# A change to a kernel

A Trainium2 kernel in raw Bass. Each change is traced through the code before it is run; then its result is given, and at the end why.

## The inputs

From the reference program:

~~~python
kernel_name = 'mk_conv_attn_hybrid_d2_conv_nhwc256_r2_672dbb'
~~~

The reference program's inputs, by name, type and shape:

~~~text
x: float32 [4, 32, 32, 128]
L0_conv_v_w: float32 [128, 256]
L0_conv_v_b: float32 [256]
L0_conv_qd_w: float32 [128, 144]
L0_conv_qd_b: float32 [144]
L0_conv_qs_w: float32 [128, 72]
L0_conv_qw_w: float32 [128, 72]
L0_conv_qw_b: float32 [72]
L0_conv_out_w: float32 [256, 128]
L0_conv_out_b: float32 [128]
L0_conv_prior: float32 [1, 1, 1, 1, 9, 2]
L0_conv_dscale: float32 [1, 1, 1, 8, 1, 1]
L1_attn_W_x: float32 [256, 128]
L1_attn_b_x: float32 [256]
L1_attn_W_slice: float32 [32, 32]
L1_attn_b_slice: float32 [32]
L1_attn_W_temp: float32 [1, 32]
L1_attn_b_temp: float32 [1]
L1_attn_W_out: float32 [128, 256]
L1_attn_b_out: float32 [128]
L1_ffn_Wr: float32 [128, 8]
L1_ffn_br: float32 [8]
L1_ffn_ln_g: float32 [8, 128]
L1_ffn_ln_b: float32 [8, 128]
L1_ffn_W1: float32 [8, 128, 512]
L1_ffn_b1: float32 [8, 512]
L1_ffn_W2: float32 [8, 512, 128]
L1_ffn_b2: float32 [8, 128]
~~~

## The kernel

This version passes the check below. Parts that the changes do not touch are left out, as marked.

~~~python
from contextlib import ExitStack
from collections import namedtuple
import concourse.bass as bass
from concourse import mybir
F32 = mybir.dt.float32
BF16 = mybir.dt.bfloat16
I32 = mybir.dt.int32
U32 = mybir.dt.uint32
ALU = mybir.AluOpType
ACT = mybir.ActivationFunctionType
AX = mybir.AxisListType.X
P = 128
B, HH, WW, C = 4, 32, 32, 128
N = HH * WW
NT = N // P
TILES = B * NT
G, GC, K = 8, 32, 9
NI, NA = 2, 4
NU, NV = 2, 2
AK = NA * K
GRID = 32
NJ = 2
BATCHES, SETS = 4, 32
QS = SETS // (2 * NJ)
CHUNK = SETS // 2
PARTS = 3
LROWS = PARTS * SETS + 1
IMAGES_GROUPS = B * G
LAST = IMAGES_GROUPS * BATCHES
COLS = 4 * G * K
QN = COLS * NT // 4
MAX_SCALE = 6.0
GN_GROUP = 4
HG, S, DH = 4, 32, 32
LOG_NEG_LOG_EPS = 2.625792
EPS = 1e-5
E, HID = 8, 512
HJ = HID // P
EJ = E * HJ
TOP = 2
ROWS = TOP * NT + E - 1
TURNS = (ROWS + 3) // 4
CHUNKS = (0, 8, 16, ROWS)
RING = 4
TAIL_RING = RING + 8
ATTENTION = 23
# ... lines 47 to 57 stand in the diff
SORT_SLOT, SORT_SLOTS = 29, 8
ROW_SLOT = 37
TURN_ROWS_SLOT = 40
TILE_SLOT = 46
PICK_SLOT, PICK_SLOTS = 1, 8
ADD_SLOT = 10
EVENTS = """
constants_made small_constants conv_weights_loaded weights_loaded x_first_loaded x_rest_loaded
grid_chain conv_consts weights_turned ffn_turned turned_copied ln_cols_copied setup_done own_wait
x_transposed x_copied out_bias_added gn_chain channel_stats group_mean spread group_var group_std normalised
differenced columns_summed columns_biased sigmoid_done position_chain edge_chain split_chain parts_ready weights_ready
rows_turned rows_copied values_stored parts_stored rows_stored
# ... lines 70 to 95 left out
def conv_attn_moe(nc, t_in, out):
    x_d = t_in["x"].rearrange("b h w c -> (b h w) c").rearrange("(b t p) c -> b p t c", t=NT, p=P)
    out_d = out.rearrange("b h w c -> (b h w) c").rearrange("(b t p) c -> b p t c", t=NT, p=P)
    with ExitStack() as ctx:
# ... lines 100 to 107 left out
        parts_dram = nc.dram_tensor("position_parts", [B, PARTS, P, G * 2 * P], BF16, kind="Internal").ap()
# ... lines 109 to 113 left out
        gn_avg = sb("gn_avg", [P, P])
        head_mask = sb("head_mask", [P, P])
        head_pick = sb("head_pick", [P, P])
# ... lines 117 to 119 left out
        vbias = sb("vbias", [P, G * GC])
        prior_b = sb("prior_b", [P, K, 2])
# ... lines 122 to 143 left out
        pos = sb("pos", [P, 2, NT * K])
        row_i = sb("row_i", [P, 2], I32)
# ... lines 146 to 148 left out
        count = sb("count", [P, GRID])
# ... lines 150 to 154 left out
        spread_b = sb("spread_b", [P, SETS, GRID], BF16)
        x_tok = sb("x_tok", [P, TILES, C])
        lp = sb("lp", [P, 2, BATCHES, 2, P], BF16)
        rw = sb("rw", [P, 2, NU, P])
        vd = sb("vd", [P, 2, GRID, GC])
        xr = sb("xr", [P, SETS, GRID])
        yr = sb("yr", [P, 3, CHUNK, GRID])
        ysb = sb("ysb", [P, 2, SETS, NU, GRID])
        xsb = sb("xsb", [P, 2, SETS, GRID, NV])
        asb = sb("asb", [P, GRID, NI, 2 * BATCHES, QS * NV])
        osp = sb("osp", [P, NT, P])
        REGION = 11776
        region = sb("region", [P, REGION])
        at = [0]
        def part(n):
            at[0] += n
            assert at[0] <= REGION, at[0]
            return region[:, at[0] - n:at[0]]
        xnorm = part(N)
        xdiff = part(N)
# ... lines 175 to 181 stand in the diff
        place_flat = part(G * 2 * P)
        place = place_flat.rearrange("p (g d n) -> p g d n", g=G, d=2)
        turn_flat = part(G * NU * P)
        turn_in = turn_flat.rearrange("p (g u n) -> p g u n", g=G, u=NU)
        stage = part(8 * P)
        wx_raw = stage[:, 0:2 * P].rearrange("p (h c) -> p h c", h=2)
        wout_raw = stage[:, 2 * P:4 * P]
        ws_raw = stage[:, 4 * P:5 * P]
# ... lines 190 to 195 stand in the diff
        pos_i = early[:, 4 * G * K:6 * G * K].bitcast(I32).rearrange("p (d n) -> p d n", d=2)
        grid_i = early[:, 6 * G * K:6 * G * K + GRID].bitcast(I32)
        spread_f = early[:, N:2 * N].rearrange("p (s q) -> p s q", s=SETS)
        at[0] = 0
        tn_tok = part(NT * C).rearrange("p (t c) -> p t c", t=NT)
        tnT = part(N)
        xpT = part(2 * N).rearrange("p (h n) -> p h n", h=2)
        xp_tok = part(NT * 256).rearrange("p (t c) -> p t c", t=NT)
        eT = part(2 * N).rearrange("p (h n) -> p h n", h=2)
        e_tok = part(NT * 256).rearrange("p (t c) -> p t c", t=NT)
        temp_sb = part(512)
# ... lines 207 to 222 left out
        tail_ring = asb[:, :, :, :, :].rearrange("p x i n m -> p (x i n m)")\
# ... lines 224 to 254 left out
        scale_col = sb("scale_col", [P, ROWS])
        shift_col = sb("shift_col", [P, ROWS])
        b1_col = sb("b1_col", [P, ROWS, HJ])
        g_w = sb("g_w", [P, TOP, NT])
        picked = sb("picked", [P, TOP * NT, C])
        rl = sb("rl", [P, NT, E])
        top_v = sb("top_v", [P, NT, 8])
        top_i = sb("top_i", [P, NT, 8], U32)
        top_f = sb("top_f", [P, NT, 2])
        g_d = sb("g_d", [P, NT])
        g_e = sb("g_e", [P, NT])
# ... lines 266 to 272 stand in the diff
            return ps[:, bank:bank + 2, :].rearrange("p a n -> p (a n)")
        def image(b):
            return x_tok[:, b * NT:(b + 1) * NT, :]
        def bank_of(b, use):
            return 6 if b < B - 1 else (6, 4, 2, 0)[use % 4]
        def hidden_bank(b, i):
            return 6 if b < B - 1 else i % 4
        def expert_bank(b, i):
            return 7 if b < B - 1 else 4 + i % 2
        def ring_of(b, i):
            size = RING if b < B - 1 else TAIL_RING
            r = i % size
            woven = (B - 1) * len(range(r, ROWS, RING)) if r < RING else 0
            return r, (b * len(range(r, ROWS, RING)) if b < B - 1 else woven) + i // size + 1
        def ring_part(r, w):
            return ring[:, r, w, :] if r < RING else tail_ring[:, r - RING, w, :]
# ... lines 289 to 294 stand in the diff
            eng.sem_inc(s.own_wait, 1)
        block = ctx.enter_context(nc.Block())
        loads = {"conv": 0, "rest": 0}
        @block.sync
        def _(sp):
            def load(dst, src, which="rest"):
                loads[which] += 1
                sp.dma_start(dst, src).then_inc(s.weights_loaded if which == "rest" else s.conv_weights_loaded, 16)
            def bc(ap, n, rows=P):
                return ap.rearrange("(o n) -> o n", o=1).broadcast_to([rows, n])
            def load_conv_weights():
                nk = G * K
                load(wd_raw, t_in["L0_conv_qd_w"], "conv")
                load(wq[:, 2 * nk:3 * nk], t_in["L0_conv_qs_w"], "conv")
                load(wq[:, 3 * nk:4 * nk], t_in["L0_conv_qw_w"], "conv")
                load(wv[:, :], t_in["L0_conv_v_w"], "conv")
                load(bd_raw, bc(t_in["L0_conv_qd_b"], 2 * nk), "conv")
                load(prior_b[:, :, :].rearrange("p k d -> p (k d)"),
                     bc(t_in["L0_conv_prior"].rearrange("a b c d k x -> (a b c d k x)"), 2 * K), "conv")
                load(dscale_b[:, :], bc(t_in["L0_conv_dscale"].rearrange("a b c g k x -> (a b c g k x)"), G), "conv")
                load(qbias[:, 3 * nk:4 * nk], bc(t_in["L0_conv_qw_b"], nk), "conv")
                load(outb_b[:, :], bc(t_in["L0_conv_out_b"], C), "conv")
# ... lines 317 to 323 stand in the diff
                load(wout_raw, t_in["L1_attn_W_out"])
                for h in range(HG):
                    load(ws_raw[h * S:(h + 1) * S, :].rearrange("p (j d) -> p j d", j=HG),
                         t_in["L1_attn_W_slice"].rearrange("g (o d) -> g o d", o=1).broadcast_to([S, HG, DH]))
                load(lng, t_in["L1_ffn_ln_g"])
                load(lnb, t_in["L1_ffn_ln_b"])
                load(b1_raw, t_in["L1_ffn_b1"].rearrange("e (j p) -> (e j) p", p=P))
                load(boutb_b[:, :], bc(t_in["L1_attn_b_out"], C))
                load(bx_b[:, :], bc(t_in["L1_attn_b_x"], 256))
                with nc.allow_non_contiguous_dma(reason="bias columns of a few hundred numbers"):
                    load(bx_col[:, :], t_in["L1_attn_b_x"].rearrange("(h p) -> p h", p=P))
# ... lines 335 to 338 left out
                load(wr[:, :], t_in["L1_ffn_Wr"])
                load(br_b[:, :], bc(t_in["L1_ffn_br"], E))
                load(b2[:, :], t_in["L1_ffn_b2"])
                sp.wait_ge(s.sort_consts, 5)
                sp.dma_start(sorted_dram.rearrange("(i p) c -> p i c", p=P),
                             zeros[:, :].rearrange("p (o c) -> p o c", o=1).broadcast_to([P, ROWS, C]))\
                  .then_inc(s.rows_zeroed, 16)
            def store_values(b):
                sp.wait_ge(s.columns_biased, NT * (b + 1))
                for g in range(G):
                    sp.dma_start(values_dram[b][g].rearrange("(t p) c -> p t c", p=P),
# ... lines 350 to 360 stand in the diff
                if ig >= 2:
                    sp.wait_ge(s.dy_summed, 2 * BATCHES * (ig - 1))
                for r in range(PARTS):
# ... lines 364 to 369 stand in the diff
                    sp.wait_ge(s.y_ready, 2 * NU * BATCHES * (ig - 1))
                sp.dma_start(rw[:, ig % 2, :, :].rearrange("p u n -> p (u n)"),
                             rows_dram[b][:, g * NU * P:(g + 1) * NU * P]).then_inc(rows_loaded[ig % 2], 16)
                if g == 0:
                    sp.wait_ge(s.values_stored, 16 * G * (b + 1))
                if ig >= 2:
                    sp.wait_ge(s.out_summed, ig - 1)
                for j in range(4):
                    sp.dma_start(vd[j * GRID:(j + 1) * GRID, ig % 2, :, :].rearrange("p x c -> p (x c)"),
                                 values_dram[b][g].rearrange("(y x) c -> y (x c)", x=GRID))\
                      .then_inc(values_loaded[ig % 2], 16)
            def store_image(b):
                sp.wait_ge(s.rows_added, TOP * NT * (b + 1))
                sp.dma_start(out_d[b], image(b)).then_inc(s.image_stored, 16)
            def load_weights(b, i):
                r, fills = ring_of(b, i)
                if i == 0:
                    sp.wait_ge(s.tiles_ready, b + 1)
                if i >= (RING if b < B - 1 else TAIL_RING):
                    sp.wait_ge(s.expert_summed, ROWS * b + i - (RING if b < B - 1 else TAIL_RING) + 1)
                elif b:
                    sp.wait_ge(s.expert_summed, ROWS * b)
                if r == RING:
                    sp.wait_ge(s.out_summed, IMAGES_GROUPS)
                e = sp.value_load(owner_no[0:1, i:i + 1], min_val=0, max_val=E - 1)
                sp.dma_start(ring_part(r, 0), t_in["L1_ffn_W1"][bass.ds(e, 1), :, :].rearrange("e d h -> d (e h)"))\
                  .then_inc(ring_loaded[r], 16)
                sp.dma_start(ring_part(r, 1).rearrange("p (j d) -> p j d", j=HJ),
                             t_in["L1_ffn_W2"][bass.ds(e, 1), :, :].rearrange("e (j p) d -> p (e j) d", p=P))\
                  .then_inc(ring_loaded[r], 16)
            def load_rows(b):
                sp.wait_ge(s.rows_sorted, 16 * TOP * NT * (b + 1))
                for q in range(3):
                    sp.dma_start(rows_in[:, CHUNKS[q]:CHUNKS[q + 1], :],
                                 sorted_dram.rearrange("(i p) c -> p i c", p=P)[:, CHUNKS[q]:CHUNKS[q + 1], :])\
                      .then_inc(tiles_loaded[q], 16)
            def store_rows_out(b, q):
                sp.wait_ge(s.expert_copied, ROWS * b + CHUNKS[q + 1])
                if b:
                    sp.wait_ge(s.rows_picked, 16 * TOP * NT * b)
                sp.dma_start(expert_dram.rearrange("(i p) c -> p i c", p=P)[:, CHUNKS[q]:CHUNKS[q + 1], :],
# ... lines 411 to 417 left out
                for i in tile_of(slot):
                    if i and i - 1 + RING < ROWS:
                        load_weights(b, i - 1 + RING)
                    for q in range(3):
                        if i == CHUNKS[q + 1]:
                            store_rows_out(b, q)
            sp.dma_start(image(0), x_d[0]).then_inc(s.x_first_loaded, 16)
            load_conv_weights()
            for b in range(1, B):
                sp.dma_start(image(b), x_d[b]).then_inc(s.x_rest_loaded, 16)
# ... lines 428 to 439 stand in the diff
                            if step == 11:
                                store_values(image_no)
                            elif step == 12:
                                store_parts(image_no)
                            else:
                                store_rows(image_no)
                else:
                    for slot in range(g * GROUP_SLOTS, (g + 1) * GROUP_SLOTS):
                        side(b - 1, slot)
                if b >= 2 and g == 2:
# ... lines 450 to 453 left out
            store_image(B - 2)
            for i in range(ROWS + 1):
                if i and i - 1 + TAIL_RING < ROWS:
                    load_weights(B - 1, i - 1 + TAIL_RING)
                for q in range(3):
                    if i == CHUNKS[q + 1]:
                        store_rows_out(B - 1, q)
            store_image(B - 1)
            sp.wait_ge(s.image_stored, 16 * B)
        @block.gpsimd
# ... lines 464 to 479 stand in the diff
                v = m[:, :].rearrange("p (a c) -> p a c", c=size)
                pl.affine_select(out=v, in_=v, compare_op=ALU.is_ge, fill=0.0, base=0,
                                 pattern=[[-size, P // size], [0, size]], channel_multiplier=1)\
                  .then_inc(s.constants_made, 1)
                pl.wait_ge(s.constants_made, done + 1)
# ... lines 485 to 502 stand in the diff
            pl.memset(zeros[:, :], 0.0).then_inc(s.sort_consts, 1)
            pl.memset(ones[:, :], 1.0).then_inc(s.sort_consts, 1)
            pl.memset(earlier[:, :], 1.0).then_inc(s.sort_consts, 1)
            pl.memset(marks[:, :, :], 0.0).then_inc(s.sort_consts, 1)
            pl.memset(reached[:, :, :], 0.0).then_inc(s.sort_consts, 1)
            pl.wait_ge(s.sort_consts, 3)
            pl.affine_select(out=earlier[:, :], in_=earlier[:, :], compare_op=ALU.is_gt, fill=0.0, base=0,
                             pattern=[[1, P]], channel_multiplier=-1).then_inc(s.sort_consts, 1)
            def sort_rows(b, m):
                c, t = m // NT, m % NT
# ... lines 513 to 537 left out
            for k in range(2 * LAST):
# ... lines 539 to 545 left out
                first = beta * SETS + pair * CHUNK
                for u in range(NU):
                    pl.tensor_tensor(ysb[:, n % 2, pair * CHUNK:(pair + 1) * CHUNK, u, :], yr[:, k % 3, :, :],
                                     rw[:, ig % 2, u, first:first + CHUNK].rearrange("p (s o) -> p s o", o=1)
                                     .broadcast_to([P, CHUNK, GRID]), ALU.mult).then_inc(s.y_ready, 1)
# ... lines 551 to 560 left out
        def _(pe):
            def prepare(b, step):
# ... lines 563 to 569 left out
                elif step == 2:
                    pe.wait_ge(s.channel_stats, b + 1)
                    pe.matmul(ps[:, 6, 0:1], gn_avg[:, :], gn_mv[:, 0:1], start=True, stop=True)\
                      .then_inc(s.group_mean, 1)
                elif step == 3:
                    pe.wait_ge(s.spread, b + 1)
                    pe.matmul(ps[:, 7, 0:1], gn_avg[:, :], gn_spread[:, :], start=True, stop=True)\
# ... lines 577 to 611 left out
            def distances(k):
                n, half = k // 2, k % 2
                ig, beta = n // BATCHES, n % BATCHES
                if beta == 0 and half == 0:
                    pe.wait_ge(parts_loaded[ig % 2], 16 * PARTS * (ig // 2 + 1))
                for d, bank, taken, done in ((0, X_BANK, s.x_taken, s.dx_summed), (1, Y_BANK, s.y_taken, s.dy_summed)):
                    if k:
                        pe.wait_ge(taken, k)
                    pe.matmul(ps[:, bank, :], lp[0:LROWS, ig % 2, beta, d, :],
                              spread_b[0:LROWS, half * CHUNK:(half + 1) * CHUNK, :].rearrange("p s q -> p (s q)"),
                              start=True, stop=True).then_inc(done, 1)
            def products(n, pair):
                for q in range(QS):
                    for j in range(NJ):
                        col = (pair * QS + q) * NJ + j
                        for i in range(NI):
                            rows = slice(64 * i, 64 * i + AK)
                            o = ps[64 * j:64 * j + 64, 2 * pair + i, :].rearrange("p (x m) -> p x m", x=GRID)
# ... lines 630 to 634 left out
            def contract(ig):
                pe.wait_ge(values_loaded[ig % 2], 16 * 4 * (ig // 2 + 1))
                pe.wait_ge(s.a_taken, 2 * BATCHES * (ig + 1))
                xs = GRID // 4
                for k in range(xs):
                    for j in range(4):
                        rows = slice(32 * j, 32 * j + 32)
                        for jc in range(4):
                            x = jc * xs + k
                            last = pe.matmul(ps[32 * jc:32 * jc + 32, j, 0:256], vd[rows, ig % 2, x, :],
                                             asb[rows, x, :, :, :].rearrange("p i n m -> p (i n m)"),
# ... lines 646 to 652 left out
            def attend(b, k):
# ... lines 654 to 681 left out
                elif k in (6, 7):
                    half = k - 6
                    if woven:
                        if half:
# ... lines 686 to 688 left out
                    for t in range(4):
                        last = pe.matmul(ps[:, bank_of(b, 4 + half) + t // 2, (t % 2) * 256:(t % 2 + 1) * 256],
                                         tnT[:, (4 * half + t) * P:(4 * half + t + 1) * P], wxT[:, :],
                                         start=True, stop=True)
                    last.then_inc(s.xp_summed, 1)
                elif k in (8, 9, 10, 11):
# ... lines 695 to 707 left out
                    pe.matmul(ps[:, bank + 1, :], head_pick[32 * i:32 * i + 32, :], rtemp[32 * i:32 * i + 32, :],
# ... lines 709 to 816 left out
                    finish(b, i - 1)
            def side(b, slot):
                if b:
                    for k in attention_pieces(slot):
                        attend(b - 1, k)
                    for q in turn_of(slot):
                        turn_rows(b - 1, q)
                    for i in tile_of(slot):
                        tile(b - 1, i)
                    return
                for image_no, step in prep_steps(PE_PREP, slot):
# ... lines 828 to 837 stand in the diff
            for n in range(LAST):
                ig, beta = n // BATCHES, n % BATCHES
                for pair in range(2):
                    k = 2 * n + pair
                    if k + 3 < 2 * LAST:
                        distances(k + 3)
                    if ig and beta == 0 and pair:
                        project(ig - 1)
                    side(ig // G, ig % G * GROUP_SLOTS + 2 * beta + pair)
                    pe.wait_ge(s.x_ready, NV * (k + 1))
                    pe.wait_ge(s.y_ready, NU * (k + 1))
# ... lines 849 to 853 left out
                        pe.wait_ge(s.conv_added, ig)
                    products(n, pair)
                if beta == BATCHES - 1:
                    side(ig // G, (ig % G + 1) * GROUP_SLOTS - 1)
                    contract(ig)
            project(IMAGES_GROUPS - 1)
            for k in range(ATTENTION):
                attend(B - 1, k)
            for q in range(TURNS):
                turn_rows(B - 1, q)
            for i in range(ROWS + 1):
# ... lines 865 to 871 stand in the diff
                    if b:
                        act.wait_ge(s.parts_stored, 16 * b)
                    act.activation(xnorm, two(6), ACT.Copy).then_inc(s.x_copied, 1)
                elif step == 3:
                    act.wait_ge(s.group_var, b + 1)
                    act.activation(gn_std[:, :], ps[:, 7, 0:1], ACT.Sqrt, bias=eps_col[:, :]).then_inc(s.group_std, 1)
                elif step == 12:
                    act.wait_ge(s.columns_biased, NT * (b + 1))
                    scale = q_flat[:, 2 * QN:3 * QN]
                    act.activation(scale, scale, ACT.Sigmoid).then_inc(s.sigmoid_done, 1)
                elif step >= 13:
# ... lines 883 to 896 left out
            def take_x(k):
# ... lines 898 to 900 left out
                half = k % 2
                act.activation(xr[:, half * CHUNK:(half + 1) * CHUNK, :].rearrange("p s q -> p (s q)"), ps[:, X_BANK, :],
# ... lines 903 to 911 left out
            def spread_out(ig):
                act.wait_ge(s.out_summed, ig + 1)
                act.wait_ge(s.projected, ig)
                for m in range(4):
                    act.activation(osp.rearrange("p (i u v) (s j) -> p i u v j s", u=NU, v=NV, j=NJ)
                                   [:, :, m % 2, :, m // 2, :],
                                   ps[:, m, 0:256].rearrange("p (i s v) -> p i v s", i=NI, v=NV),
# ... lines 919 to 983 left out
            def side(b, slot):
# ... lines 985 to 991 left out
                for image_no, step in prep_steps(ACT_PREP, slot):
# ... lines 993 to 995 left out
            for _, step in ACT_PREP:
# ... lines 997 to 1013 left out
                attend(B - 1, k)
            for i in range(ROWS):
                gelu(B - 1, i)
        @block.vector
        def _(dve):
            def chain(sem, ins, value):
                ins.then_inc(sem, 1)
                dve.wait_ge(sem, value)
            def along(a, n):
                return a.rearrange("p (m o) -> p m o", o=1).broadcast_to([P, a.shape[1], n])
            def across(a, n):
# ... lines 1025 to 1031 stand in the diff
                chain(s.small_constants, dve.tensor_scalar(pos_i[:, 1, :], pos_i[:, 1, :], 5, None,
                                                           ALU.logical_shift_right), 3)
                dve.tensor_copy(row_f[:, :], row_i[:, 1:2])
                chain(s.small_constants, dve.tensor_copy(pos[:, :, :], pos_i), 4)
                dve.tensor_scalar(third[:, 0:1], row_f[:, :], float(2 * K), None, ALU.is_ge)
                chain(s.small_constants, dve.tensor_scalar(third[:, 1:2], row_f[:, :], float(3 * K), None, ALU.is_ge), 5)
                chain(s.small_constants, dve.tensor_tensor(third[:, 0:1], third[:, 1:2], third[:, 0:1], ALU.subtract), 6)
                chain(s.small_constants, dve.scalar_tensor_tensor(pick[:, 1:2], row_f[:, :], float(K), third[:, 0:1],
# ... lines 1040 to 1051 stand in the diff
                nk = G * K
                dve.wait_ge(s.conv_weights_loaded, 16 * loads["conv"])
                dve.tensor_copy(wq[:, 0:2 * nk].rearrange("p (d m) -> p d m", d=2),
                                wd_raw.rearrange("p (m d) -> p d m", d=2)).then_inc(s.conv_consts, 1)
                for d in range(2):
                    last = dve.tensor_tensor(
                        qbias[:, d * nk:(d + 1) * nk].rearrange("p (g k) -> p g k", g=G),
                        bd_raw.rearrange("p (g k d) -> p d g k", g=G, d=2)[:, d, :, :],
                        prior_b[:, :, d].rearrange("p (o k) -> p o k", o=1).broadcast_to([P, G, K]), ALU.add)
                last.then_inc(s.conv_consts, 1)
                chain(s.conv_consts, dve.tensor_copy(
                    qbias[:, 2 * nk:3 * nk].rearrange("p (g k) -> p g k", g=G),
                    dscale_b[:, :].rearrange("p (g o) -> p g o", o=1).broadcast_to([P, G, K])), 3)
            def prepare(b, step):
# ... lines 1066 to 1074 left out
                elif step == 2:
# ... lines 1076 to 1078 left out
                    chain(s.gn_chain, dve.tensor_tensor(gn_diff[:, :], gn_mv[:, 0:1], ps[:, 6, 0:1], ALU.subtract),
# ... lines 1080 to 1082 left out
                elif step == 3:
                    dve.wait_ge(s.group_std, b + 1)
                    chain(s.gn_chain, dve.reciprocal(gn_r[:, :], gn_std[:, :]), 4 * b + 4)
                    chain(s.normalised, dve.tensor_scalar(xnorm, xnorm, gn_mean[:, :], gn_r[:, :],
                                                          ALU.subtract, ALU.mult), b + 1)
# ... lines 1088 to 1090 left out
                    chain(s.differenced, dve.tensor_tensor(row_diff[:, WW:N], xnorm[:, WW:N], xnorm[:, 0:N - WW],
                                                           ALU.subtract), 2 * b + 1)
                elif step == 15:
# ... lines 1094 to 1096 left out
                    dve.tensor_tensor(xd[:, :, 1:WW], rd[:, :, 1:WW], rd[:, :, 0:WW - 1], ALU.subtract)\
# ... lines 1098 to 1101 left out
                elif 4 <= step < 12:
# ... lines 1103 to 1112 left out
                    if t == 0:
                        dve.tensor_tensor(v_sb[:, t, :], ps[:, bank + 1, 0:G * GC], vbias[:, :], ALU.add)\
# ... lines 1115 to 1122 left out
                    edge_weights(b)
            part_of = lambda q: q_all[:, q, :, :, :, :].rearrange("p g i a k -> p g i (a k)")
            def find_places(b):
                q2 = q_flat[:, 0:2 * QN].rearrange("p (d n) -> p d n", d=2)
                sig = q_flat[:, 2 * QN:3 * QN]
                dve.wait_ge(s.sigmoid_done, b + 1)
                chain(s.position_chain, dve.scalar_tensor_tensor(
                    q2, q2, MAX_SCALE, sig.rearrange("p (o n) -> p o n", o=1).broadcast_to([P, 2, QN]),
                    ALU.mult, ALU.mult), 3 * b + 1)
                for d in range(2):
                    v = q_flat[:, d * QN:(d + 1) * QN].rearrange("p (g m) -> p g m", g=G)
# ... lines 1134 to 1153 stand in the diff
                sig = q_flat[:, 2 * QN:3 * QN]
                w = q_flat[:, 3 * QN:4 * QN]
                for d in range(2):
                    chain(s.edge_chain, dve.tensor_scalar(sig, q_flat[:, d * QN:(d + 1) * QN], -1.0, float(WW),
                                                          ALU.mult, ALU.add), 5 * b + 3 * d + 1)
                    chain(s.edge_chain, dve.tensor_scalar(sig, sig, 0.0, 1.0, ALU.max, ALU.min), 5 * b + 3 * d + 2)
                    if d == 0:
                        chain(s.edge_chain, dve.tensor_tensor(w, w, sig, ALU.mult), 5 * b + 3)
                for u in range(NU):
                    half = slice(u * NV * K, (u + 1) * NV * K)
                    last = dve.tensor_tensor(turn_in[:, :, u, :].rearrange("p g (i n) -> p g i n", i=NI)[:, :, :, half],
                                             part_of(3)[:, :, :, half], part_of(2)[:, :, :, half], ALU.mult)
                last.then_inc(s.weights_ready, 1)
            def turn_weights():
                dve.wait_ge(s.ln_cols_copied, 4)
                dve.tensor_tensor(ws_bd[:, :], ws_bd[:, :], head_mask[:, :], ALU.mult)
                dve.wait_ge(s.weights_loaded, 16 * loads["rest"])
                dve.tensor_scalar(wt_bd[:, :], head_mask[:, :], wt_col[:, :], None, ALU.mult)
                dve.tensor_scalar(bslice_col[:, :], bslice_raw[:, :], -LOG_NEG_LOG_EPS, None, ALU.add)\
                   .then_inc(s.setup_done, 1)
            def take_y(k):
                dve.wait_ge(s.dy_summed, k + 1)
                if k >= 3:
                    dve.wait_ge(s.y_ready, NU * (k - 2))
                dve.tensor_scalar(yr[:, k % 3, :, :].rearrange("p s q -> p (s q)"), ps[:, Y_BANK, :], 0.0, 1.0,
                                  ALU.max, ALU.min).then_inc(s.y_taken, 1)
            def take(n, pair):
                ig, beta = n // BATCHES, n % BATCHES
# ... lines 1182 to 1187 stand in the diff
            def conv_add(ig):
                b = ig // G
                dve.wait_ge(s.projected, ig + 1)
                dve.wait_ge(s.conv_added, ig)
                dve.wait_ge(s.out_bias_added, B if b else 1)
                dve.tensor_tensor(image(b), image(b), two(2).rearrange("p (t c) -> p t c", t=NT), ALU.add)\
                   .then_inc(s.conv_added, 1)
            def attend(b, k):
                img = image(b)
                one = lambda t: x_tok[:, b * NT + t, :]
                if k == 0:
# ... lines 1199 to 1207 left out
                elif k == 1:
                    dve.wait_ge(s.values_stored, 16 * G * B)
                    dve.wait_ge(s.parts_stored, 16 * B)
# ... lines 1211 to 1215 left out
                    for t in range(NT):
                        last = dve.tensor_scalar(tn_tok[:, t, :], one(t), f_mv[:, t, 0:1], f_r[:, t:t + 1],
                                                 ALU.subtract, ALU.mult)
# ... lines 1219 to 1229 left out
                elif k in (6, 7):
                    half = k - 6
                    dve.wait_ge(s.xp_summed, 2 * b + half + 1)
                    dve.tensor_tensor(xp_tok[:, 4 * half:4 * half + 4, :],
                                      two(bank_of(b, 4 + half)).rearrange("p (t c) -> p t c", t=4),
                                      bx_b[:, :].rearrange("p (o c) -> p o c", o=1).broadcast_to([P, 4, 256]),
                                      ALU.add).then_inc(s.xp_copied, 1)
                elif k in (8, 9, 10, 11):
# ... lines 1238 to 1240 left out
                    half = eT[:, h, c * 512:(c + 1) * 512]
                    dve.tensor_tensor(half, half, ps[:, bank_of(b, 6 + i) + 1, :], ALU.mult).then_inc(s.logits_done, 1)
# ... lines 1243 to 1256 left out
                elif k == 14:
                    dve.wait_ge(s.slice_sums, b + 1)
                    dve.tensor_tensor(bdE, ps[:, bank_of(b, 12), 0:256].rearrange("p (h n) -> p h n", h=2),
                                      head_mask[:, :].rearrange("p (o n) -> p o n", o=1).broadcast_to([P, 2, P]),
# ... lines 1261 to 1275 left out
                elif k == 17:
                    dve.wait_ge(s.en_std1, b + 1)
                    chain(s.en_chain, dve.reciprocal(norms[:, :, 1], f_sd[:, :]), 4 * b + 2)
                    for t in range(NT):
                        last = dve.tensor_scalar(tn_tok[:, t, :], one(t), norms[:, t, 0:1], norms[:, t, 1:2],
                                                 ALU.subtract, ALU.mult)
# ... lines 1282 to 1290 left out
                elif k == 18:
                    dve.wait_ge(s.en_std2, b + 1)
                    chain(s.en_ready, dve.reciprocal(norms[:, :, 3], f_sd[:, :]), b + 1)
                    for t in range(NT):
                        last = dve.tensor_scalar(xn_tok[:, t, :], tn_tok[:, t, :], norms[:, t, 2:3], norms[:, t, 3:4],
                                                 ALU.subtract, ALU.mult)
# ... lines 1297 to 1306 left out
            def pick_experts(b):
# ... lines 1308 to 1319 left out
                dve.tensor_tensor(g_d[:, :], top_v[:, :, 1], top_v[:, :, 0], ALU.subtract)\
# ... lines 1321 to 1364 left out
            def find_columns(b):
                CC = 5
                chain(s.own_chain, dve.tensor_tensor(owner, reached[:, :, 0:E], reached[:, :, 1:E + 1],
                                                     ALU.subtract), CC * b + 1)
# ... lines 1369 to 1404 left out
            def side(b, slot):
# ... lines 1406 to 1408 left out
                    for q in turn_of(slot):
                        scale_rows(b - 1, q)
                    for i in tile_of(slot):
                        if i:
                            copy_rows(b - 1, i - 1)
                    if b >= 2:
                        for m in share_of(slot, ADD_SLOT, PICK_SLOTS, TOP * NT):
                            add_rows(b - 2, m)
                    return
                for image_no, step in prep_steps(DVE_PREP, slot):
                    prepare(image_no, step)
# ... lines 1420 to 1428 stand in the diff
                ig, beta = n // BATCHES, n % BATCHES
                for pair in range(2):
                    k = 2 * n + pair
                    if k + 3 < 2 * LAST:
                        take_y(k + 3)
                    if beta == 0 and pair == 1 and ig:
                        conv_add(ig - 1)
                    side(ig // G, ig % G * GROUP_SLOTS + 2 * beta + pair)
                    take(n, pair)
                if beta == BATCHES - 1:
# ... lines 1439 to 1467 left out
~~~

## The check

Each version is built for the chip and then run in the instruction-level simulator with its race detector on. The run must end, and the outputs must be finite and agree with the reference within bounds. A version can fail by a data race, a semaphore race, a deadlock, NaN or inf, wrong values, a read of memory that it has not written, or a refusal by the build. The simulator fills memory that was never written with NaN and refuses most reads of bytes that still belong to an earlier tile. The race detector takes semaphore waits and drains, with what follows from them, as order. Queue order serves between TensorE's matmuls and transposes, except in the row-tile case below; on another engine it does not order a compute instruction's write after an earlier compute instruction's read, whatever the distance. It also counts as data races, when nothing orders them, two engines on one PSUM bank and 32-partition quadrant, reads included; two matmuls from different row tiles of one tiling mode into one bank and quadrant; and two Pool instructions in which different Q7 cores both read or both write the same 16 partitions, the cores being counted from each operand's start partition. A wait on an engine's compute instruction covers its earlier compute instructions. Most reads of SBUF or PSUM bytes last written under another tensor's name are refused, padding included.

## Change 1, to the kernel above

~~~diff
--- before.py
+++ after.py
@@ -47,11 +47,11 @@
 GROUP_SLOTS = 2 * BATCHES + 1
 SLOTS = G * GROUP_SLOTS
 PREP_SLOTS = 23
-PE_PREP = ((0, 0), (3, 2), (4, 3)) + tuple((7 + t, 4 + t) for t in range(NT)) + ((21, 13), (22, 14))
-ACT_PREP = ((0, 0), (4, 3), (15, 12), (21, 13), (22, 14))
+PE_PREP = ((0, 0), (3, 2), (4, 3)) + tuple((7 + t, 4 + t) for t in range(NT)) + ((20, 13), (21, 14))
+ACT_PREP = ((0, 0), (4, 3), (15, 12), (20, 13), (21, 14))
 DVE_PREP = (((1, 1), (3, 2), (5, 3), (6, 15)) + tuple((7 + t, 4 + t) for t in range(NT))
-            + ((15, 16), (16, 12), (17, 17), (18, 18), (19, 19)))
-SP_PREP = ((14, 11), (18, 12), (22, 14))
+            + ((15, 16), (16, 12), (17, 19), (18, 17), (19, 18)))
+SP_PREP = ((14, 11), (19, 12), (21, 14))
 TURN_SLOT, BIAS_SLOT = PREP_SLOTS * (B - 1), PREP_SLOTS * (B - 1) + 2
 ATTENTION_SLOTS = (2, 3, 5, 6, 7, 8, 10, 11, 12, 13, 14, 15, 17, 18, 19, 20, 21, 22, 23, 24, 27, 29, 30)
 WEIGHT_SLOT = 28
@@ -175,7 +175,7 @@
         v_flat = part(NT * G * GC)
         v_sb = v_flat.rearrange("p (t m) -> p t m", t=NT)
         row_diff = v_flat[:, 0:N]
-        parts = region[:, 0:PARTS * G * P].bitcast(BF16).rearrange("p (r n) -> p r n", r=PARTS)
+        parts_late = region[:, 0:PARTS * G * P].bitcast(BF16).rearrange("p (r n) -> p r n", r=PARTS)
         q_flat = part(COLS * NT)
         q_all = q_flat.rearrange("p (q g i a k) -> p q g i a k", q=4, g=G, i=NI, a=NA)
         rowstage = q_flat[:, 0:G * NU * P].rearrange("p (g n) -> p g n", g=G)
@@ -190,6 +190,8 @@
         lng = stage[0:E, 5 * P:6 * P]
         lnb = stage[0:E, 6 * P:7 * P]
         b1_raw = stage[0:EJ, 7 * P:8 * P]
+        parts_early = asb[:, 16:28, :, :, :].rearrange("p x i n m -> p (x i n m)").bitcast(BF16)\
+            .rearrange("p (r n) -> p r n", r=PARTS)
         early = asb[:, 0:8, :, :, :].rearrange("p x i n m -> p (x i n m)")
         wd_raw = early[:, 0:2 * G * K]
         bd_raw = early[:, 2 * G * K:4 * G * K]
@@ -266,7 +268,7 @@
         g_den = sb("g_den", [P, NT])
         ps = ctx.enter_context(nc.psum_tensor("ps", [P, 8, 512], F32))
         X_BANK, Y_BANK = 4, 5
-        VB_CLEAR = 10
+        EARLY_CLEAR = 9
         def pcol(bank, t):
             return ps[:, bank + t // 4, (t % 4) * P:(t % 4 + 1) * P]
         def two(bank):
@@ -289,6 +291,10 @@
         ring_loaded = (s.ring_0, s.ring_1, s.ring_2, s.ring_3, s.ring_4, s.ring_5, s.ring_6, s.ring_7, s.ring_8,
                        s.ring_9, s.ring_10, s.ring_11)
         tiles_loaded = (s.tiles_loaded_0, s.tiles_loaded_1, s.tiles_loaded_2)
+        def parts_of(b):
+            return parts_late if b else parts_early
+        def used(flat):
+            return flat.rearrange("p (m n) -> p m n", n=P // NI)[:, :, 0:AK]
         def prep_bank(b, t):
             return 6 if b else 6 - 2 * (t % 2)
         def own_wait(eng):
@@ -317,7 +323,7 @@
                 for j in range(4):
                     load(outw[j * GC:(j + 1) * GC, :, :],
                          t_in["L0_conv_out_w"].rearrange("(g c) o -> c g o", g=G), "conv")
-                sp.wait_ge(s.constants_made, VB_CLEAR)
+                sp.wait_ge(s.constants_made, EARLY_CLEAR)
                 load(vbias[0:1, :], bc(t_in["L0_conv_v_b"], G * GC, 1), "conv")
             def load_other_weights():
                 load(wx_raw, t_in["L1_attn_W_x"].rearrange("(h p) c -> p h c", p=P))
@@ -350,11 +356,11 @@
                                  v_sb[:, :, g * GC:(g + 1) * GC]).then_inc(s.values_stored, 16)
             def store_parts(b):
                 sp.wait_ge(s.parts_ready, b + 1)
-                sp.dma_start(parts_dram[b].rearrange("r p n -> p r n"), parts).then_inc(s.parts_stored, 16)
+                sp.dma_start(parts_dram[b].rearrange("r p n -> p r n"), parts_of(b)).then_inc(s.parts_stored, 16)
             def store_rows(b):
                 sp.wait_ge(s.rows_copied, 2 * (b + 1))
                 sp.dma_start(rows_dram[b], rowstage.rearrange("p g n -> p (g n)")).then_inc(s.rows_stored, 16)
-            def load_group(ig):
+            def load_places(ig):
                 b, g = ig // G, ig % G
                 if g == 0:
                     sp.wait_ge(s.parts_stored, 16 * (b + 1))
@@ -364,6 +370,8 @@
                     sp.dma_start(lp[r * SETS:(r + 1) * SETS, ig % 2, :, :, :].rearrange("p b d n -> p b (d n)"),
                                  parts_dram[b][r].rearrange("(b p) (g n) -> g p b n", b=BATCHES, g=G)[g])\
                       .then_inc(parts_loaded[ig % 2], 16)
+            def load_weights_values(ig):
+                b, g = ig // G, ig % G
                 if g == 0:
                     sp.wait_ge(s.rows_stored, 16 * (b + 1))
                 if ig >= 2:
@@ -428,12 +436,14 @@
             load_other_weights()
             store_values(0)
             store_parts(0)
+            load_places(0)
             store_rows(0)
-            load_group(0)
+            load_weights_values(0)
             for ig in range(IMAGES_GROUPS):
                 b, g = ig // G, ig % G
                 if ig + 1 < IMAGES_GROUPS:
-                    load_group(ig + 1)
+                    load_places(ig + 1)
+                    load_weights_values(ig + 1)
                 if b == 0:
                     for slot in range(g * GROUP_SLOTS, (g + 1) * GROUP_SLOTS):
                         for image_no, step in prep_steps(SP_PREP, slot):
@@ -464,16 +474,7 @@
         def _(pl):
             pl.memset(ident[:, :], 0.0).then_inc(s.constants_made, 1)
             pl.memset(gn_avg[:, :], 1.0 / GN_GROUP).then_inc(s.constants_made, 1)
-            pl.memset(head_mask[:, :], 1.0).then_inc(s.constants_made, 1)
-            pl.memset(head_pick[:, :], 0.0).then_inc(s.constants_made, 1)
-            pl.memset(vbias[:, :], 0.0).then_inc(s.constants_made, 1)
-            pl.memset(spread_f, 0.0).then_inc(s.constants_made, 1)
-            pl.iota(pos_i.rearrange("p d (t k) -> p (d t) k", t=NT), pattern=[[0, 2], [P, NT], [0, K]], base=0,
-                    channel_multiplier=1).then_inc(s.constants_made, 1)
-            pl.iota(row_i[:, :], pattern=[[0, 2]], base=0, channel_multiplier=1).then_inc(s.constants_made, 1)
-            pl.iota(grid_i, pattern=[[1, GRID]], base=0, channel_multiplier=0).then_inc(s.constants_made, 1)
-            pl.memset(lp[:, :, :, :, :].rearrange("p r b d n -> p (r b d n)"), 1.0).then_inc(s.constants_made, 1)
-            pl.wait_ge(s.constants_made, VB_CLEAR)
+            pl.wait_ge(s.constants_made, 2)
             pl.affine_select(out=ident[:, :], in_=ident[:, :], compare_op=ALU.not_equal, fill=1.0, base=0,
                              pattern=[[-1, P]], channel_multiplier=1).then_inc(s.constants_made, 1)
             def block_diagonal(m, size, done):
@@ -485,18 +486,28 @@
                 pl.affine_select(out=v, in_=v, compare_op=ALU.is_ge, fill=0.0, base=size - 1,
                                  pattern=[[size, P // size], [0, size]], channel_multiplier=-1)\
                   .then_inc(s.constants_made, 1)
-            block_diagonal(gn_avg, GN_GROUP, 11)
+            block_diagonal(gn_avg, GN_GROUP, 3)
+            pl.iota(pos_i.rearrange("p d (t k) -> p (d t) k", t=NT), pattern=[[0, 2], [P, NT], [0, K]], base=0,
+                    channel_multiplier=1).then_inc(s.constants_made, 1)
+            pl.iota(row_i[:, :], pattern=[[0, 2]], base=0, channel_multiplier=1).then_inc(s.constants_made, 1)
+            pl.iota(grid_i, pattern=[[1, GRID]], base=0, channel_multiplier=0).then_inc(s.constants_made, 1)
+            pl.memset(vbias[:, :], 0.0).then_inc(s.constants_made, 1)
+            pl.memset(spread_f, 0.0).then_inc(s.constants_made, 1)
+            for r in range(PARTS):
+                pl.wait_ge(s.constants_made, 10 + r)
+                pl.affine_select(out=spread_f, in_=spread_f, compare_op=ALU.not_equal, fill=1.0, base=-SETS * r,
+                                 pattern=[[-1, SETS], [0, GRID]], channel_multiplier=1).then_inc(s.constants_made, 1)
             pl.memset(place_flat, 0.0).then_inc(s.constants_made, 1)
             pl.memset(turn_flat, 0.0).then_inc(s.constants_made, 1)
-            for r in range(PARTS):
-                if r:
-                    pl.wait_ge(s.constants_made, 15 + r)
-                pl.affine_select(out=spread_f, in_=spread_f, compare_op=ALU.not_equal, fill=1.0, base=-SETS * r,
-                                 pattern=[[-1, SETS], [0, GRID]], channel_multiplier=1).then_inc(s.constants_made, 1)
-            block_diagonal(head_mask, DH, 18)
+            pl.memset(parts_early.rearrange("p r n -> p (r n)"), 0.0).then_inc(s.constants_made, 1)
+            pl.memset(lp[:, :, :, :, :].rearrange("p r b d n -> p (r b d n)"), 1.0).then_inc(s.constants_made, 1)
+            pl.memset(head_mask[:, :], 1.0).then_inc(s.constants_made, 1)
+            pl.memset(head_pick[:, :], 0.0).then_inc(s.constants_made, 1)
+            pl.wait_ge(s.constants_made, 19)
+            block_diagonal(head_mask, DH, 19)
             for q in range(4):
                 if q:
-                    pl.wait_ge(s.constants_made, 20 + q)
+                    pl.wait_ge(s.constants_made, 21 + q)
                 v = head_pick[:, :].rearrange("p (j g) -> p j g", g=S)
                 pl.affine_select(out=v, in_=v, compare_op=ALU.not_equal, fill=1.0, base=-32 * q,
                                  pattern=[[-S // HG, HG], [0, S]], channel_multiplier=1).then_inc(s.constants_made, 1)
@@ -828,10 +839,10 @@
                     prepare(image_no, step)
                 if slot == TURN_SLOT:
                     turn_weights()
-            pe.wait_ge(s.constants_made, 13)
+            pe.wait_ge(s.constants_made, 5)
             for _, step in PE_PREP:
                 prepare(0, step)
-            pe.wait_ge(s.constants_made, 24)
+            pe.wait_ge(s.constants_made, 25)
             pe.wait_ge(s.grid_chain, 2)
             for k in range(3):
                 distances(k)
@@ -865,7 +876,7 @@
                 tile(B - 1, i)
         @block.scalar
         def _(act):
-            act.wait_ge(s.small_constants, 9)
+            act.wait_ge(s.small_constants, 8)
             def prepare(b, step):
                 if step == 0:
                     act.wait_ge(s.x_transposed, b + 1)
@@ -1025,7 +1036,7 @@
                 return a.rearrange("p (o m) -> p o m", o=1).broadcast_to([P, n, a.shape[1]])
             def small_constants():
                 dve.memset(eps_col[:, :], EPS).then_inc(s.small_constants, 1)
-                dve.wait_ge(s.constants_made, 18)
+                dve.wait_ge(s.constants_made, 8)
                 dve.tensor_copy(count[:, :], grid_i).then_inc(s.small_constants, 1)
                 dve.tensor_scalar(row_i[:, 1:2], row_i[:, 0:1], 63, None, ALU.bitwise_and)
                 dve.tensor_scalar(pos_i[:, 0, :], pos_i[:, 0, :], WW - 1, None, ALU.bitwise_and)
@@ -1040,12 +1051,15 @@
                                                                   ALU.is_ge, ALU.add), 7)
                 dve.tensor_scalar(pick[:, 0:1], pick[:, 1:2], -1.0, 1.0, ALU.mult, ALU.add)\
                    .then_inc(s.small_constants, 1)
+            def spread_constants():
+                dve.wait_ge(s.constants_made, 13)
                 last = PARTS * SETS
                 chain(s.small_constants, dve.tensor_scalar(
                     spread_f[last:last + 1, :, :],
                     grid_i[last:last + 1, :].rearrange("p (o q) -> p o q", o=1).broadcast_to([1, SETS, GRID]),
                     -1.0, 1.0, ALU.mult, ALU.add), 9)
                 dve.tensor_copy(spread_b[:, :, :], spread_f).then_inc(s.grid_chain, 2)
+                dve.wait_ge(s.constants_made, 19)
                 dve.tensor_scalar(full_tiles[:, :], count[:, 0:E], float(P), None, ALU.mult)
                 dve.tensor_tensor(before_e[:, :, :], along(count[:, 0:E], E), across(count[:, 0:E], E), ALU.is_gt)
             def conv_constants():
@@ -1134,20 +1148,24 @@
                     last = dve.tensor_tensor(v, v, pos[:, d, :].rearrange("p (o m) -> p o m", o=1)
                                              .broadcast_to([P, G, NT * K]), ALU.add)
                 chain(s.position_chain, last, 3 * b + 2)
+                if b == 0:
+                    dve.wait_ge(s.constants_made, 17)
                 for d in range(2):
                     last = dve.tensor_scalar(place[:, :, d, :].rearrange("p g (i n) -> p g i n", i=NI)[:, :, :, 0:AK],
                                              part_of(d), -2.0, WW - 1.0, ALU.max, ALU.min)
                 chain(s.position_chain, last, 3 * b + 3)
             def split_places(b, half):
-                if half == 0:
+                if half == 0 and b:
                     dve.wait_ge(s.values_stored, 16 * G * (b + 1))
+                left = used(place_flat)
                 for r in range(PARTS):
                     if (r > 0) != half:
                         continue
-                    chain(s.split_chain, dve.tensor_copy(parts[:, r, :], place_flat), 5 * b + 2 * r + 1)
+                    taken = used(parts_of(b)[:, r, :])
+                    chain(s.split_chain, dve.tensor_copy(parts_of(b)[:, r, :], place_flat) if b else
+                          dve.tensor_copy(taken, left), 5 * b + 2 * r + 1)
                     if r < PARTS - 1:
-                        chain(s.split_chain, dve.tensor_tensor(place_flat, place_flat, parts[:, r, :], ALU.subtract),
-                              5 * b + 2 * r + 2)
+                        chain(s.split_chain, dve.tensor_tensor(left, left, taken, ALU.subtract), 5 * b + 2 * r + 2)
                     else:
                         dve.sem_inc(s.parts_ready, 1)
             def edge_weights(b):
@@ -1182,6 +1200,8 @@
                 dve.wait_ge(s.a_summed, 2 * n + pair + 1)
                 if beta == 0:
                     dve.wait_ge(s.out_summed, ig)
+                    if ig == 0:
+                        dve.wait_ge(s.parts_stored, 16)
                 dve.tensor_copy(asb[:, :, :, 2 * beta + pair, :].rearrange("p x i m -> p i x m"),
                                 ps[:, 2 * pair:2 * pair + 2, :].rearrange("p i (x m) -> p i x m", x=GRID))\
                    .then_inc(s.a_taken, 1)
@@ -1420,9 +1440,11 @@
                 if slot == TURN_SLOT:
                     turn_weights()
             small_constants()
-            conv_constants()
             for _, step in DVE_PREP:
                 prepare(0, step)
+                if step == 15:
+                    conv_constants()
+                    spread_constants()
             for k in range(3):
                 take_y(k)
             for n in range(LAST):
~~~

### Trace

1. The diff in order.
- Slot tables: PE and ACT steps 13, 14 move to slots 20, 21. DVE runs step 19 before 17 and 18. SP stores at 14, 19, 21.
- `parts` splits into `parts_late` (region) and `parts_early` (`asb[:, 16:28]`).
- `VB_CLEAR` 10 becomes `EARLY_CLEAR` 9; helpers `parts_of`, `used` appear.
- `load_group` splits in two, with `load_places(0)` ahead of `store_rows(0)`.
- Pool constants are reordered, with one more memset; waits on `constants_made` and `small_constants` are renumbered.
- DVE: `spread_constants` and `conv_constants` run after step 15; image 0 loses its `values_stored` wait, writes only used columns, and `take` gains a `parts_stored` wait.

2. Pool counts. ident 1, gn_avg 2, wait 2, ident select 3, gn_avg selects 4 and 5 (wait 4 between). Iotas 6, 7, 8; vbias 9; spread_f 10. The selects wait 10, 11, 12 and make 11, 12, 13. place 14, turn 15, parts_early 16, lp 17, head_mask 18, head_pick 19. After wait 19 the head_mask selects are 20 and 21 (wait 20), and head_pick 22 to 25 with waits 22, 23, 24 from `21 + q`. Every dependent Pool pair has its wait, and all operands start at partition 0, so no core split differs.

3. Consumers of these counts. PE waits 5: ident and gn_avg complete. SP waits 9: vbias is cleared before its row-0 DMA. DVE waits 8 for the iotas, 13 for spread_f. PE waits 25 before `distances`, covering head_pick. DVE's head_mask use in `turn_weights` needs 21; it follows `ln_cols_copied`, which should rest on PE turns issued after PE's wait for 25. No count is short.

4. Does SP overwrite `lp` before Pool's fill at 17, now that 9 does not cover it? `load_places(0)` waits `parts_stored`, after `parts_ready`, after DVE's `find_places(0)` with `constants_made, 17`. Closed through DVE. The same wait covers place (14), turn_in (15) and parts_early (16).

5. `small_constants`: eps 1, count 2, chains 3 to 7, pick 8; the spread chain is 9. ACT at 8 has eps_col and pick. `spread_b` is copied after chain 9, and `grid_chain` 2 releases PE. `conv_constants` waits only on loads gated by Pool 9, and nothing visible in steps 1, 2, 3 and 15 reads its results, so no cycle appears. The lines that add the output bias are left out.

6. Space of `parts_early`. One x of `asb` holds 2·8·16 = 256 floats; 12 give 3072 floats = 6144 bf16 = 3·2048. `early` ends at x = 8, so they do not overlap. The bytes carry the name `asb` throughout.

7. Unwritten columns. `used` sees 32 blocks of 64 and takes 36. For image 0 the other 28 are zero from Pool's memset, so the DMA reads written bytes. For later images the full copy brings place_flat's zeros there. Subtracting only used columns leaves those zeros alone. Split chain 5b+1 to 5b+5 is unchanged.

8. Does `take(0, 0)` overwrite `parts_early` while SP stores it? It writes all x of asb, but `if ig == 0: dve.wait_ge(s.parts_stored, 16)` precedes it. The store needs only `parts_ready`, given earlier. No race and no cycle.

9. Step 19 ahead of 17. `edge_weights` reads parts 0 to 3 of q_flat; the splits read only place_flat. `position_chain` 3b+3 is waited before either. ACT may now write `rowstage` over q_flat during the splits; that follows PE's turn, released by `weights_ready` on DVE's last q_flat reader, whose completion covers the earlier ones. turn_in of image b follows columns of image b from PE, issued after its turns of b−1.

10. Image 0's removed `values_stored` wait also protected v_flat from image 1: `row_diff` is v_flat[0:1024], and the DMA of `store_values(0)` reads it. Image 1's steps 3 and 15 are at slots 5 and 6, so k = 5 and 6. At k = 5 DVE first runs `take_y(8)`, which needs `dy_summed` 9. PE's `distances(8)` has n = 4, ig = 1, beta = 0 and waits `parts_loaded[1]`. SP issues `load_places(1)` only after `load_weights_values(0)`, which waits `values_stored, 16 * G`. So the write follows the completed stores. The same path passes `rows_stored` 16, covering q_flat at slot 7.

11. xnorm of image 1: ACT still waits `parts_stored, 16 * b`, which follows DVE's use of image 0's columns, hence PE's reads. `parts_late` for b = 1 to 3 still waits `values_stored`.

12. SP order. `load_places(0)` waits for a store whose producer is DVE alone; `store_rows(0)` then needs PE and ACT, whose steps 13 and 14 rest on `weights_ready`, given before the splits. For image 1, the values store at slot 14 precedes the split at 18; parts are ready at 19 and rows at 21, matching SP's 14, 19, 21. No circle.

13. Another lost order: `parts_loaded[0]` formerly implied `rows_copied` 2 because SP stored rows first. Now `distances(0)` may write banks 4 and 5 while ACT copies step 14's PSUM. If step 14 of image 0 used banks 4 and 5, that would be a bank conflict, as the Trainium skill's PSUM page says of a TensorE write against a ScalarE read of one bank and quadrant. The banks of steps 13 and 14 are in left-out lines; `prep_bank(b, t)` is written for t, and banks 6 and 7 hold one half of 1024 columns. Column reads of bank 4 by DVE are done before `parts_ready`.

14. Image 1's step 0 into banks 6 and 7 at slot 0 needs `rows_copied`. Image 2's step 0 comes at slot 23, two slots after step 14, and ahead of it PE's `distances(24)` waits `x_taken` 24, whose take ACT issues after that copy. The printed lines show no fault.

15. Weighing. Counts, spaces, zero fill and SP order agree. The riskiest visible access is DVE's row_diff over v_flat, ordered by `take_y(8)` through `load_places(1)` behind `values_stored`. What remains is step 13's unseen bank and the unseen bias lines. The forecast is a pass, with a data race as the main alternative.

Verdict before the run: it passes the check (chance of passing: 72 in 100).

### Result

The version passed the check. It also gave the right result on a Trainium2 chip.

## Why change 1 passed

A near version produced NaN or inf:

~~~text
NonfiniteError: region has 629 nan elements, 0.07998148600260416%
~~~

From that version to this one:

~~~diff
--- before.py
+++ after.py
@@ -1163,5 +1163,6 @@
                         continue
                     taken = used(parts_of(b)[:, r, :])
-                    chain(s.split_chain, dve.tensor_copy(taken, left), 5 * b + 2 * r + 1)
+                    chain(s.split_chain, dve.tensor_copy(parts_of(b)[:, r, :], place_flat) if b else
+                          dve.tensor_copy(taken, left), 5 * b + 2 * r + 1)
                     if r < PARTS - 1:
                         chain(s.split_chain, dve.tensor_tensor(left, left, taken, ALU.subtract), 5 * b + 2 * r + 2)
~~~

The easiest place to break is the unused padding of the position parts. `used` keeps 36 of every 64 columns, yet `store_parts` sends all 6144 bf16 columns of `parts_of(b)`. Image 0 is safe because Pool clears `parts_early` and DVE waits for count 17.

`parts_late` is never cleared. It is a bf16 view of the first 3072 floats of `region`, which hold `xnorm`, `xdiff` and half of `v_flat`. `dve.tensor_copy(parts_of(b)[:, r, :], place_flat) if b` keeps it right: the full copy writes the gaps too, and `place_flat`'s gaps are zero from Pool's memset and nothing printed writes them before the last store of parts; `eT` and `e_tok`, which overlie them, come after attention's wait for `parts_stored, 16 * B`.

The near version copied `taken, left` for every image. The other 28 columns of each 64 then kept old fp32 bytes, and a half-word of such bytes can be a bf16 NaN.

The message fits: 629 at 0.07998% means 786432 elements, exactly 128 · 6144. About 128 · 2688 / 2 low halves at roughly 1 in 256 give some 670 NaNs. The message names only `region`; the reader is likely the store of image 1. The rule comes from the code and the message: a nonfinite value is refused on the way, even in columns that `products` never selects.

The trace in hindsight. The forecast was right. Step 7 decided it: "the full copy brings place_flat's zeros there" is exactly the line on which the near version differs. Step 15 nevertheless ranked `row_diff` over `v_flat` as the riskiest access; step 10's ordering of it, through `take_y(8)` and `values_stored`, recounts correctly.

Step 9 is false in "the splits read only place_flat": the subtract also reads `taken`, in `parts_early` or `parts_late`. Its conclusion about `q_flat` stands, since neither lies there.

Steps 3, 5, 13 and 14 rested partly on left-out lines: `ln_cols_copied`, the users of the constants, and the banks and waits of steps 13, 14 and 0. The pass settles the doubt over the bank conflict and the bias for the simulator, and adds one right result on a chip.

To carry over. When a copy is narrowed to the used columns but a later DMA still moves the whole buffer, check for each buffer it can target what the skipped columns hold, especially where a bf16 view lies over old fp32 data.
